# A change to a kernel

A Trainium2 kernel in raw Bass. Each change is traced through the code before it is run; then its result is given, and at the end why.

## The inputs

From the reference program:

~~~python
kernel_name = 'mk_flamingo_gated_d1_seqx_r8_ee8ec2'
~~~

The reference program's inputs, by name, type and shape:

~~~text
x: float32 [32, 128, 128]
ctx_1024: float32 [32, 128, 128]
g_xattn: float32 [1]
g_ffn: float32 [1]
L0_xattn_Wqkv: float32 [128, 384]
L0_xattn_bqkv: float32 [384]
L0_xattn_Wqkv_aux: float32 [128, 384]
L0_xattn_bqkv_aux: float32 [384]
L0_xattn_Wo: float32 [128, 128]
L0_xattn_bo: float32 [128]
L0_xattn_g: float32 [16]
L0_ffn_gate_w: float32 [64, 128]
L0_ffn_gate_bias: float32 [64]
L0_ffn_We_gate: float32 [64, 128, 64]
L0_ffn_We_up: float32 [64, 128, 64]
L0_ffn_We_down: float32 [64, 64, 128]
L0_ffn_Ws_gate: float32 [128, 64]
L0_ffn_Ws_up: float32 [128, 64]
L0_ffn_Ws_down: float32 [64, 128]
~~~

## The kernel

This version passes the check below. Parts that the changes do not touch are left out, as marked.

~~~python
from contextlib import ExitStack
import concourse.bass as bass
from concourse import mybir
F32 = mybir.dt.float32
F32R = mybir.dt.float32r
BF16 = mybir.dt.bfloat16
FP16 = mybir.dt.float16
ALU = mybir.AluOpType
ACT = mybir.ActivationFunctionType
AXX = mybir.AxisListType.X
P = 128
H, DH = 16, 8
# ... lines 13 to 29 left out
E, F = 64, 64
# ... lines 31 to 44 left out
def wait(eng, sem, value):
    if isinstance(value, int) and value <= 0:
        return
    eng.wait_ge(sem, value)
# ... lines 49 to 52 left out
def build(nc, x, ctx, g_xattn, g_ffn, Wqkv, bqkv, Wqkv_aux, bqkv_aux, Wo, bo, g_head,
          gate_w, gate_bias, We_gate, We_up, We_down, Ws_gate, Ws_up, Ws_down, out):
    NB = x.shape[0]
    CH = 2
    TC = CH * P
    base = (nc.sbuf_base + 63) // 64 * 64
    end = nc.sbuf_usable_end
    BODIES = NB // (2 * CH)
    x2d = nc.dram_tensor("x2_scratch", (NB, P, P), F32, kind="Internal").ap()
    q_d = nc.dram_tensor("q_scratch", (NB // CH, PART + 1, P, CH, P), BF16, kind="Internal").ap()
    q0_d = nc.dram_tensor("first_q_scratch", (CH, PART + 1, P, P), BF16, kind="Internal").ap()
    k0_d = nc.dram_tensor("first_k_scratch", (CH, PART + 2, P, 2, P), BF16, kind="Internal").ap()
    k_d = nc.dram_tensor("k_scratch", (NB // CH, PART + 2, P, CH, 2, P), BF16, kind="Internal").ap()
    with ExitStack() as ctx_:
# ... lines 67 to 81 left out
        gw_in = keep("gw_in", [E, P], F32)
        gbias = keep("gbias", [P, E], F32)
        xld = keep("xld", [P, 4, P], F32)
        g_in, xl_in = sem("gate_loaded"), sem("x2_loaded_for_norm")
        NEX = E + 2
        NP = NEX // 2
# ... lines 88 to 94 left out
        cw_in = [sem(f"cwb_loaded{i}") for i in range(2)]
        GP = 3
# ... lines 97 to 100 left out
        gwT = keep("gwT", [P, E], F32)
        wts_d = nc.dram_tensor("wts_scratch", (NB // 4, NEX, 4 * P), F32, kind="Internal").ap()
# ... lines 103 to 127 left out
def attention(nc, sem, m, m_cw, psum, v):
# ... lines 129 to 134 left out
    NEX, NP, gwT, wts_d, cw_in, cwb, GP = (v[n] for n in ("NEX", "NP", "gwT", "wts_d", "cw_in", "cwb", "GP"))
    xhi, xlo = v["xhi0"], v["xlo0"]
    NB, CH, TC = v["NB"], v["CH"], v["TC"]
    gw_in, gbias, xld, g_in, xl_in = v["gw_in"], v["gbias"], v["xld"], v["g_in"], v["xl_in"]
    NC = NB // CH
    BODY = 2 * CH
    LOOPS = NB // BODY
# ... lines 142 to 146 left out
    late = NC - 3
    stack_q, stack_k = [], []
    for i in range(NST):
# ... lines 150 to 152 left out
        if i == late % NST:
            m_late = Map(nc, base, m.at)
        if i == (late + 1) % NST:
            hhi_at = base
        if i == (late + 2) % NST:
# ... lines 158 to 201 left out
    K = 4
    T = K * P
    EPG = E // NG
    f_xn = m_late("f_xn", [P, K, P], F32)
    f_xT = m_late("f_xT", [P, T], F32)
# ... lines 207 to 210 left out
    f_sig = m_late("f_sig", [P, K, E], F32)
# ... lines 212 to 215 left out
    f_masked = m_late("f_masked", [P, K, E], F32)
# ... lines 217 to 220 left out
    f_rep = m_late("f_rep", [P, K, E], F32)
# ... lines 222 to 224 left out
    s_bank, st_bank, o_bank, misc = psum[0:2], psum[2:4], psum[4:6], psum[6:8]
    GR = K * NG
    f_sig_p = s_bank[0][:, 0:K * E]
    f_sc_p = s_bank[0][:, K * E:K * E + 4 * GR].rearrange("p (g e) -> p g e", e=4)
# ... lines 229 to 247 left out
    qk_ev, ka_ev, v_ev = sem("qk_copied"), sem("ka_copied"), sem("v_ready")
# ... lines 249 to 255 left out
    nm_neg, nm_hi, nm_ok, nm_mm, nm_ev = (sem(n) for n in (
        "max_negated", "nmax_hi", "nmax_ready", "nmax_transposed", "nmaxT_ready"))
    neg = misc[1][:, P:P + 4 * HH].rearrange("p (e h) -> p e h", h=HH)
# ... lines 259 to 262 left out
    at_mm, at_ev, wo_mm = sem("att_transposed"), sem("attT_ready"), sem("wo_done")
    xb_ok, x2_ok = sem("xres_biased"), sem("x2_ready")
    x2_st = v["x2_st"]
    cv_hi, cv_lo = sem("weights_hi_ready"), sem("weights_lo_ready")
    fc_ok, fg_mm, fg_ev = sem("first_consts"), sem("gate_w_transposed"), sem("gate_wT_ready")
    fst_ok, fmv_ok, fvar_ok, frs_ok, fxn_ok = (sem(f"first_{n}") for n in ("stats", "mv", "var", "rstd", "xn"))
    fxt_mm, fhi_ok, fxT_ok, flo_ok = (sem(f"first_{n}") for n in ("x2_transposed", "xhi", "xT", "xlo"))
    flg_mm, fe_ok, fs_ok, frt, frd_ok, frw_ok, fwt_mm = (sem(f"first_{n}") for n in (
        "logits", "exponentials", "sigmoids", "route_step", "route_denominators", "route_weights", "weights_turned"))
    warm_ok = sem("silu_table_warm")
    fwt_ev, fwt_st = sem("first_wT_ready"), sem("first_wT_stored")
    x_v = x.rearrange("(n k) t d -> n t k d", k=CH)
    c_v = ctx.rearrange("(n k) t d -> n t k d", k=CH)
    x2_v = x2d.rearrange("(n k) t d -> n t k d", k=CH)
    q_v = q_d.rearrange("n s (d h) c t -> n (s d) (h c t)", d=DH)
    q0_v = q0_d.rearrange("c s (d h) t -> c (s d) (h t)", d=DH)
    k0_v = k0_d.rearrange("c s (d h) a t -> c (s d) (h a t)", d=DH)
    k_v = k_d.rearrange("n s (d h) c a t -> n (s d) (h c a t)", d=DH)
    SPLITS = 1 + CH
    EACH_E = 10
    FIRST_E = E // LOOPS
    LAST_E = E - FIRST_E - EACH_E * (LOOPS - 3)
    wts_v = wts_d.rearrange("c (p two) t -> c two p t", two=2)
# ... lines 286 to 295 stand in the diff
    def pair_lo(q):
        return w_lo[:, :, q, :]
    def pair_hi(q):
        return w_hi[:, q, :, :]
    one = lambda a: a.rearrange("(a n) -> a n", a=1)
    col = lambda a: a.rearrange("(n a) -> n a", a=1)
    def q_of(n):
        own = stack_q[n % NST][:]
        return own if n else own.rearrange("p h c t -> p (h c t)").rearrange("p (c h t) -> p h c t", c=CH, h=HH)
    def k_of(n):
        own = stack_k[n % NST][:]
        return own if n else own.rearrange("p h c a t -> p (h c a t)").rearrange("p (c h a t) -> p h c a t", c=CH, h=HH, a=2)
    def weight_loads(sp):
        sp.dma_start(wqkv[:], v["Wqkv"].rearrange("d (o n) -> d o n", o=3)).then_inc(w_qkv_in, 16)
        sp.dma_start(wqkva[:], v["Wqkv_aux"].rearrange("d (o n) -> d o n", o=3)).then_inc(w_qkv_in, 16)
    def bias_loads(sp):
        turned = lambda a: a.rearrange("(h d a) -> d h a", d=DH, a=1)
        for i, b in enumerate((turned(v["bqkv"][0:P]), turned(v["bqkv"][P:2 * P]), turned(v["bqkv_aux"][P:2 * P]))):
            sp.dma_start(bcol[:, i:i + 1], b, allow_slow_non_contiguous=True).then_inc(c_in, 16)
    def gate_side(eng, a):
        eng.dma_start(gc[:, a:a + 1], v["g_head"].rearrange("(h a b) -> h a b", a=1, b=1).to_broadcast([H, DH, 1])
                      ).then_inc(gate_in, 16)
# ... lines 318 to 320 left out
    def on_sp(sp):
# ... lines 322 to 375 left out
        def expert_weights(g, j):
            if g in (0, LOOPS - 2):
                e0, ne, done = ((0, FIRST_E, w_in[0]), (E - LAST_E, LAST_E, w_in[2]))[g > 0]
# ... lines 379 to 388 left out
        def small_weights(j):
            if j == 0:
                sp.dma_start(gw_in[:], v["gate_w"]).then_inc(g_in, 16)
                sp.dma_start(gbias[:], one(v["gate_bias"]).to_broadcast([P, E])).then_inc(g_in, 16)
# ... lines 393 to 420 left out
        def body(g, last):
            for j in range(2):
# ... lines 423 to 425 left out
                if n + 4 < NC:
                    load_x(n + 4)
                if not last:
# ... lines 429 to 434 left out
                elif not last and j == 0:
                    expert_weights(g, 0)
                    expert_weights(g, 1)
                if not last:
                    load_stack_k(n + 2)
                if n > 0:
                    store_x2(n - 1, 1 - j)
                if n + 3 < NC:
                    store_q(n + 3, 1 - i)
                if g == 0:
                    small_weights(j)
                if g == LOOPS - 2 and j == 0:
                    for t in range(2):
                        sp.wait_ge(x2_st[t], 16)
                    sp.dma_start(xld[:], x2_four[0]).then_inc(xl_in, 16)
        for g in range(LOOPS - 2):
            body(g, False)
        body(LOOPS - 2, False)
        body(LOOPS - 1, True)
        sp.wait_ge(fxn_ok, 2)
        sp.dma_start(xld[:], x2_four[1]).then_inc(xl_in, 16)
        sp.wait_ge(fwt_ev, 1)
        sp.dma_start(wts_d[0], f_wT[:]).then_inc(fwt_st, 16)
        sp.wait_ge(fwt_st, 16)
        sp.wait_ge(lo_ok, SPLITS * NC)
        for i in range(2):
# ... lines 461 to 466 stand in the diff
                             ).then_inc(cw_in[gr], 16)
        store_x2(NC - 1, 1)
    def on_pool(pool):
        pool.memset(ident[:], 0.0).then_inc(ident_step, 1)
        pool.wait_ge(ident_step, 1)
        pool.affine_select(out=ident[:], in_=ident[:], compare_op=ALU.not_equal, fill=1.0, base=0,
                           pattern=[[-1, P]], channel_multiplier=1).then_inc(ident_step, 1)
        pool.wait_ge(ident_step, 2)
        pool.tensor_copy(ident_bf[:], ident[:]).then_inc(ident_ok, 1)
        pool.memset(mhalf[:], -0.5).then_inc(kones_ok, 1)
        pool.memset(ones[:], 1.0).then_inc(kones_ok, 1)
        pool.memset(zero[:], 0.0).then_inc(kones_ok, 1)
        pool.memset(eps[:], EPS).then_inc(kones_ok, 1)
        pool.wait_ge(kones_ok, 4)
        def root(n):
            wait(pool, var_ok, n + 1)
            pool.tensor_tensor(rstd[:], var[:], mhalf[:], ALU.pow).then_inc(rstd_ok, 1)
        def root_and_shift(n):
            wait(pool, mv_ok, n + 1)
            wait(pool, xn_ok, n)
            pool.tensor_tensor(var[:], mv[:, :, 1], eps[:], ALU.add).then_inc(var_eps, 1)
            wait(pool, var_eps, n - 2)
# ... lines 489 to 493 left out
        def split(n, half, c):
            e, i = SPLITS * n + half * (c + 1), n % 2
            at = slice(0, TC) if half == 0 else slice(c * TC, (c + 1) * TC)
# ... lines 497 to 499 left out
            wait(pool, (qk_ev, ka_ev)[half], n + 1)
# ... lines 501 to 514 left out
        def splits(n):
            if 2 < n < NC - 1:
# ... lines 517 to 579 left out
        def body(g, left):
            for j in range(2):
                n, b = 2 * g + j, BODY * g + CH * j
                if 0 < n and b - 1 + CH * NST < NB:
# ... lines 584 to 588 left out
                if n == NC - 2:
                    pool.wait_ge(st_mm, UNITS * b)
                    pool.wait_ge(xb_ok, n + 1)
                    pool.memset(f_wT[E:NEX, :], 1.0).then_inc(fc_ok, 1)
                    pool.wait_ge(fc_ok, 3)
                if left == 1 and j == 1:
# ... lines 595 to 597 left out
                if b + CH * NST < NB:
# ... lines 599 to 601 left out
                if n + 3 < NC:
# ... lines 603 to 607 left out
    def on_act(act):
# ... lines 609 to 611 left out
        act.activation(warm[:], zero[:], ACT.Exp).then_inc(warm_ok, 1)
# ... lines 613 to 628 left out
        def gates():
            act.wait_ge(gate_in, 16 * 6)
            act.activation(ge[:], gc[:], ACT.Exp, scale=-1.0).then_inc(cstep_a, 1)
            act.activation(tg_x[:], tg_x[:], ACT.Tanh).then_inc(tanh_ok, 1)
            act.activation(tg_f[:], tg_f[:], ACT.Tanh).then_inc(tanh_ok, 1)
        def evac_t(n, i):
            wait(act, t_mm, n + 1)
            act.activation(xcT[i][:].rearrange("p a t -> p (a t)"), misc[1][:], ACT.Copy).then_inc(t_ev, 1)
        def copy_qk(n):
            wait(act, qk_mm, n + 1)
            wait(act, lo_ok, SPLITS * n)
            for o, t in ((0, full_q[:]), (1, full_k[:, :, 0, :])):
                ins = act.activation(t, misc[0][:, o * TC:(o + 1) * TC].rearrange("p (c t) -> p c t", c=CH),
                                     ACT.Identity, bias=bcol[:, o:o + 1])
            ins.then_inc(qk_ev, 1)
        def copy_first_ka(n):
            wait(act, ka_mm, n + 1)
            act.activation(full_k[:, :, 1, :], misc[0][:, 0:TC].rearrange("p (c t) -> p c t", c=CH),
                           ACT.Identity, bias=bcol[:, 2:3]).then_inc(ka_ev, 1)
        def copy_v(n, i):
            wait(act, v_mm, n + 1)
            for a in range(2):
                c0 = a * (DH + 1)
                ins = act.activation(V[i][:, a, :, :, c0:c0 + DH],
                                     misc[0][:, a * TC:(a + 1) * TC].rearrange("p (c h d) -> p c h d", h=H, d=DH),
                                     ACT.Copy)
            ins.then_inc(v_ev, 1)
        def shift_rows(b):
            wait(act, nm_ev, b + 1)
            act.dma_start(q_of(b // CH)[SHIFT:SHIFT + 8, :, b % CH, :], nmaxT[:]).then_inc(shift, 16)
        def exps(b, r):
# ... lines 660 to 662 left out
            act.activation(prob[pair % RP][:].rearrange("p u k -> p (u k)"), wide[:], ACT.Exp,
# ... lines 664 to 671 left out
        def copy_o(b, par):
            wait(act, pv_ok, UNITS * (b + 1))
            wait(act, ot_mm, b)
            act.activation(osb[:].rearrange("p u q -> p (u q)"), o_bank[par][:], ACT.Copy).then_inc(o_ev, 1)
        def copy_att(b, par):
            wait(act, at_mm, b + 1)
            wait(act, wo_mm, b)
            act.activation(attT[:].rearrange("p a q -> p (a q)"), o_bank[par][:, 0:2 * P], ACT.Copy).then_inc(at_ev, 1)
        def high_of(q):
            act.activation(pair_hi(q), pair_raw(q), ACT.Copy).then_inc(cv_hi, 1)
        def first_gate():
            act.wait_ge(fg_mm, 1)
            act.activation(gwT[:], misc[0][:, 0:E], ACT.Copy).then_inc(fg_ev, 1)
        def first_norm(half):
            act.wait_ge(frs_ok, 2)
            for k in range(2 * half, 2 * half + 2):
                ins = act.activation(f_xn[:, k, :], xld[:, k, :], ACT.Identity, bias=f_shift[:, k:k + 1],
                                     scale=f_rstd[:, k:k + 1])
            ins.then_inc(fxn_ok, 1)
        def first_operand():
            act.wait_ge(fxt_mm, 1)
            act.activation(xhi[:], misc[0][:], ACT.Copy).then_inc(fhi_ok, 1)
        def first_xT():
# ... lines 695 to 701 stand in the diff
            act.wait_ge(fc_ok, 3)
            act.activation(f_wT[0:E, :], misc[0][0:E, :], ACT.Copy).then_inc(fwt_ev, 1)
        evac_t(0, 0)
        clear_stack_q(0).then_inc(stack_clear, 1)
        clear_stack_q(1).then_inc(stack_clear, 1)
        act.wait_ge(c_in, 16 * 3)
        copy_qk(0)
        evac_t(1, 1)
        copy_first_ka(0)
        gates()
        copy_qk(1)
        copy_first_ka(1)
        act.wait_ge(v_zero, 3)
        copy_v(0, 0)
        evac_t(2, 0)
        clear_last_stack()
        copy_qk(2)
        shift_rows(0)
        def body(g, left):
            last, before_last = left == 0, left == 1
            for k in range(BODY):
                b, n, i, odd = BODY * g + k, 2 * g + k // CH, k // CH, k % CH
                first = b == 0
# ... lines 725 to 730 stand in the diff
                        q = SPLIT_AT.index((n, odd, r))
                        if 2 * q + 1 < E - LAST_E:
                            act.wait_ge(w_in[0], 16 * 4 * (1 + max(0, -((FIRST_E - 2 * q - 2) // EACH_E))))
                        if q == NP - 1:
                            act.wait_ge(w_zero, 3)
                            act.wait_ge(w_in[1], 16 * 3)
# ... lines 737 to 755 stand in the diff
                    if odd and r == 1 and n + 3 < NC:
                        copy_qk(n + 3)
                    if r == 2 and not first:
                        copy_att(b - 1, 1 - odd)
                    if not odd and r == 2 and n + 3 < NC:
                        evac_t(n + 3, 1 - i)
                    if odd and r == 2 and n + 4 < NC:
# ... lines 763 to 769 stand in the diff
        body(LOOPS - 2, 1)
        body(LOOPS - 1, 0)
        act.wait_ge(warm_ok, 1)
        act.activation(warm[:], zero[:], ACT.Silu).then_inc(warm_ok, 1)
        return copy_o, copy_att
    def on_dve(dve):
        nc.vector.memset(nmax[:], 0.0)
        nc.vector.memset(tick[:], 0.0).then_inc(cstep_v, 1)
        def shift_rows_of_k():
            dve.wait_ge(ident_ok, 1)
            by_source = ident[:, SHIFT:SHIFT + 8].rearrange("p (f a s) -> p a f s", f=2, a=2)
            for c in range(4):
                ins = nc.vector.tensor_reduce(kones[:, c:c + 1], by_source[:, c // 2], mybir.AxisListType.XY, ALU.max)
            ins.then_inc(kones_rows, 1)
            dve.wait_ge(kones_rows, 1)
        def clear_stack(i):
            for a in range(2):
                one_col = kones[:, 2 * a:2 * a + 2].bitcast(F32).unsqueeze(1).to_broadcast([P, HH * CH, P // 2])
                ins = nc.vector.tensor_copy(stack_k[i][:].rearrange("p h c a t -> p (h c) a t")[:, :, a, :].bitcast(F32), one_col)
            ins.then_inc(stack_zero, 1)
        def gate_consts():
            dve.wait_ge(cstep_a, 1)
            nc.vector.tensor_scalar(ge[:], ge[:], 1.0, None, ALU.add).then_inc(cstep_v, 1)
            dve.wait_ge(cstep_v, 2)
            nc.vector.reciprocal(gc[:], ge[:]).then_inc(cstep_v, 1)
            dve.wait_ge(cstep_v, 3)
            nc.vector.tensor_scalar(gc[:, 0:1], gc[:, 0:1], -1.0, 1.0, ALU.mult, ALU.add).then_inc(cstep_v, 1)
        def bias_row():
            dve.wait_ge(bo_mm, 1)
            dve.wait_ge(tanh_ok, 2)
            nc.vector.scalar_tensor_tensor(out=bo_row[:], in0=misc[1][:, 0:P], scalar=1.0, in1=bo_row[:],
# ... lines 801 to 843 left out
        def evac_nmax(b):
            wait(dve, nm_mm, b + 1)
            wait(dve, shift, 16 * b)
            nc.vector.tensor_copy(nmaxT[:], misc[1][0:4 * H, 0:P // 2].bitcast(BF16)).then_inc(nm_ev, 1)
        def copy_ka(n):
            wait(dve, ka_mm, n + 1)
            nc.vector.tensor_scalar(full_k[:, :, 1, :], misc[0][:, 0:TC].rearrange("p (c t) -> p c t", c=CH),
                                    bcol[:, 2:3], None, ALU.add).then_inc(ka_ev, 1)
        def normalise(b, par):
# ... lines 853 to 855 left out
            nc.vector.reciprocal(rden[:], o[:, :, DH:2 * DH + 2:DH + 1]).then_inc(rd_ok, 1)
# ... lines 857 to 861 left out
        def residual(b, n, i, odd):
            wait(dve, wo_mm, b + 1)
            wait(dve, xb_ok, n + 1)
            if not odd:
                wait(dve, x2_st[i], 8 * (n - i))
            nc.vector.scalar_tensor_tensor(out=x2[i][:, odd, :], in0=o_bank[odd][:, 0:P], scalar=tg_x[:, 0:1],
                                           in1=xin[n % NX][:, odd, :], op0=ALU.mult, op1=ALU.add).then_inc(x2_ok, 1)
        def first_stats(part):
            if part < 2:
                dve.wait_ge(xl_in, 16)
                for k in range(2 * part, 2 * part + 2):
                    ins = nc.vector.bn_stats(f_stats[:, k, :], xld[:, k, :])
                ins.then_inc(fst_ok, 1)
            else:
                dve.wait_ge(fst_ok, 2)
                for k in range(K):
                    ins = nc.vector.bn_aggr(f_mv[:, k, :], f_stats[:, k, :])
                ins.then_inc(fmv_ok, 1)
                dve.wait_ge(fmv_ok, 1)
                nc.vector.tensor_scalar(f_negm[:], f_mv[:, :, 0], -1.0, None, ALU.mult).then_inc(fvar_ok, 1)
                nc.vector.tensor_scalar(f_var[:], f_mv[:, :, 1], EPS, None, ALU.add).then_inc(fvar_ok, 1)
        def first_lo():
            dve.wait_ge(fhi_ok, 1)
            dve.wait_ge(fxT_ok, 1)
            nc.vector.tensor_tensor(xlo[:], misc[0][:], xhi[:].bitcast(F32), ALU.subtract).then_inc(flo_ok, 1)
        def first_route(part):
            done = lambda k: dve.wait_ge(frt, k)
            tt = nc.vector.tensor_tensor
            sig, sp = f_sig_p, f_sc_p
            halves = lambda t: t.rearrange("p k (g h e) -> p k g h e", g=NG, h=2)
# ... lines 892 to 901 stand in the diff
                    tt(to.rearrange("p (k g) e -> p k g e", k=K), logit[:, :, :, h], bias[:, :, :, h],
                       ALU.add).then_inc(frt, 1)
            if part == 2:
                done(2)
                tt(f_top_p, sp[:, :, 0:2], f_sc_s[:, :, 0:2], ALU.max).then_inc(frt, 1)
                tt(f_top_s[:], sp[:, :, 2:4], f_sc_s[:, :, 2:4], ALU.max).then_inc(frt, 1)
                tt(f_low_p, sp[:, :, 0:2], f_sc_s[:, :, 0:2], ALU.min).then_inc(frt, 1)
                tt(f_low_s[:], sp[:, :, 2:4], f_sc_s[:, :, 2:4], ALU.min).then_inc(frt, 1)
            if part == 3:
                done(6)
                tt(f_mid_b, f_top_p, f_top_s[:], ALU.min).then_inc(frt, 1)
                tt(f_tb_p, f_top_p[:, :, 0:1], f_top_s[:, :, 0:1], ALU.max).then_inc(frt, 1)
                tt(f_tb_s[:], f_top_p[:, :, 1:2], f_top_s[:, :, 1:2], ALU.max).then_inc(frt, 1)
                tt(f_low_b[:], f_low_p, f_low_s[:], ALU.max).then_inc(frt, 1)
            if part == 4:
                done(10)
                tt(f_top_c, f_tb_p, f_tb_s[:], ALU.max).then_inc(frt, 1)
                tt(f_mid_c, f_tb_p, f_tb_s[:], ALU.min).then_inc(frt, 1)
                tt(f_lb_p, f_mid_b[:, :, 0:1], f_low_b[:, :, 0:1], ALU.max).then_inc(frt, 1)
                tt(f_lb_s[:], f_mid_b[:, :, 1:2], f_low_b[:, :, 1:2], ALU.max).then_inc(frt, 1)
            if part == 5:
                done(14)
# ... lines 924 to 928 left out
            if part == 6:
# ... lines 930 to 933 left out
            if part == 7:
# ... lines 935 to 939 left out
            if part == 8:
# ... lines 941 to 951 left out
            if part == 9:
# ... lines 953 to 956 left out
            if part == 10:
# ... lines 958 to 962 left out
            if part == 11:
                done(25)
                nc.vector.scalar_tensor_tensor(out=f_wsel[:].rearrange("p k e -> p (k e)"),
                                               in0=f_rep[:].rearrange("p k e -> p (k e)"), scalar=MARK, in1=sig,
                                               op0=ALU.is_lt, op1=ALU.mult).then_inc(frt, 1)
            if part == 12:
# ... lines 969 to 973 left out
            if part == 13:
                dve.wait_ge(frd_ok, 2)
                nc.vector.reciprocal(f_wsum_p, f_wsum_p).then_inc(frd_ok, 1)
                dve.wait_ge(frd_ok, 3)
                tt(f_wnorm[:], f_wsel[:], f_wsum_p.unsqueeze(2).to_broadcast([P, K, E]), ALU.mult).then_inc(frw_ok, 1)
        def split(n, i, half, c):
            e = SPLITS * n + half * (c + 1)
            at = slice(0, TC) if half == 0 else slice(c * TC, (c + 1) * TC)
# ... lines 982 to 984 left out
            wait(dve, (qk_ev, ka_ev)[half], n + 1)
# ... lines 986 to 1004 left out
        split(1, 1, 0, 0)
        norm(2)
        gate_consts()
        split(1, 1, 1, 0)
        split(1, 1, 1, 1)
        for u in range(UNITS):
            maxima(0, 0, u)
        minus_max(0, 0, 3)
        evac_nmax(0)
        for u in range(AHEAD):
            maxima(1, 1, u)
            if u == 4:
                copy_ka(2)
        def body(g, left):
            last = left == 0
            for k in range(BODY):
                b, n, i, odd = BODY * g + k, 2 * g + k // CH, k // CH, k % CH
                first = b == 0
                one_more, two_more = not (last and k == BODY - 1), not (last and k >= BODY - 2)
                for u in range(UNITS):
                    if u + AHEAD < UNITS:
                        if one_more:
                            maxima(b + 1, 1 - odd, u + AHEAD)
                    elif two_more:
# ... lines 1029 to 1035 stand in the diff
                        norm_mean(3)
                    if u == 3 and first:
                        bias_row()
                    if u == 3 and not first:
                        normalise(b - 1, 1 - odd)
                    if u == 5 and odd and n + 3 < NC:
                        copy_ka(n + 3)
                    if u == 5 and not odd and n + 4 < NC:
                        norm_sums(n + 4)
                    if u == 7 and not first:
                        residual(b - 1, *((n, i, 0) if odd else (n - 1, 1 - i, 1)))
                    if u == 7 and not odd and n + 4 < NC:
# ... lines 1048 to 1054 stand in the diff
                            first_route(part)
        for g in range(LOOPS - 2):
            body(g, 2)
        body(LOOPS - 2, 1)
        body(LOOPS - 1, 0)
        return normalise, residual
    def on_pe(pe):
        def transposes(n, i):
            wait(pe, xn_ok, n + 1)
            wait(pe, x_in[n % NX], 32 * (n // NX + 1))
            for c in range(CH):
                nc.tensor.transpose(misc[1][:, c * P:(c + 1) * P], xn[:, c, :], ident[:])
            for c in range(CH):
                ins = nc.tensor.transpose(misc[1][:, TC + c * P:TC + (c + 1) * P], cin[i][:, c, :], ident[:])
            ins.then_inc(t_mm, 1)
        def project_qk(n, i):
            wait(pe, t_ev, n + 1)
            for o in range(2):
                ins = nc.tensor.matmul(misc[0][:, o * TC:(o + 1) * TC], wqk[:, o, :], xcT[i][:, 0, :],
                                       start=True, stop=True)
            ins.then_inc(qk_mm, 1)
        def project_ka(n, i):
            wait(pe, qk_ev, n + 1)
            nc.tensor.matmul(misc[0][:, 0:TC], wqk[:, 2, :], xcT[i][:, 1, :],
                             start=True, stop=True).then_inc(ka_mm, 1)
        def project_v(n, i, a):
            for c in range(CH):
                o = (a * CH + c) * P
                ins = nc.tensor.matmul(misc[0][:, o:o + P], xcT[i][:, a, c * P:(c + 1) * P],
# ... lines 1084 to 1086 left out
        def scores(b, u, j):
# ... lines 1088 to 1098 left out
            at = slice(*SCORE_ROWS[h // HH])
# ... lines 1100 to 1103 left out
        def shifted(b, u, j):
# ... lines 1105 to 1110 left out
            at = slice(*SHIFTED_ROWS[h // HH])
# ... lines 1112 to 1115 left out
        def weighted(b, par, u, n, i):
            a, h0 = u % 2, (u // 2) * HPU
            if u == 0:
                wait(pe, v_ev, n + 1)
# ... lines 1120 to 1126 left out
            ins.then_inc(pv_ok, 1)
        def turn_o(b, par):
            wait(pe, o_ev, b + 1)
            for r in range(4):
                ins = nc.tensor.transpose(o_bank[par][:, r * P:(r + 1) * P], osb[:, r, :], ident[:])
            ins.then_inc(ot_mm, 1)
        def turn_att(b, par):
            wait(pe, at_ok, b + 1)
            for a in range(2):
                ins = nc.tensor.transpose(o_bank[par][:, a * P:(a + 1) * P], att[:, a].rearrange("q h d -> q (h d)"),
                                          ident[:])
            ins.then_inc(at_mm, 1)
        def out_proj(b, par):
            wait(pe, at_ev, b + 1)
            o = o_bank[par][:, 0:P]
            nc.tensor.matmul(o, attT[:, 0, :], wo[:, 0, :], start=True, stop=False)
            nc.tensor.matmul(o, attT[:, 1, :], wo[:, 1, :], start=False, stop=True).then_inc(wo_mm, 1)
        def turn_max(b):
            wait(pe, nm_ok, b + 1)
            nc.tensor.transpose(misc[1][:, 0:P // 2].bitcast(BF16),
                                nmax[:].rearrange("p e s h -> p (e s h)"), ident_bf[:]).then_inc(nm_mm, 1)
        def first_turn_gate():
            pe.wait_ge(g_in, 32)
# ... lines 1150 to 1169 stand in the diff
            ins.then_inc(fwt_mm, 1)
        def bias_of_v():
            pe.wait_ge(wo_ok, 4)
            pe.wait_ge(kones_ok, 4)
            for half in range(2):
                ins = nc.tensor.matmul(misc[1][:, 0:P], ones[:], wob[:, half, :], start=half == 0, stop=half == 1)
            ins.then_inc(bo_mm, 1)
        pe.wait_ge(ident_ok, 1)
        transposes(0, 0)
        pe.wait_ge(wqk_ok, 3)
        project_qk(0, 0)
        transposes(1, 1)
        project_ka(0, 0)
        pe.wait_ge(ka_ev, 1)
        project_qk(1, 1)
        project_ka(1, 1)
        pe.wait_ge(ka_ev, 2)
        project_v(0, 0, 0)
        project_v(0, 0, 1)
        wait(pe, t_ev, 2)
        transposes(2, 0)
        for u in range(UNITS):
            scores(0, u, 0)
            scores(0, u, 1)
        pe.wait_ge(v_ev, 1)
        project_qk(2, 0)
        turn_max(0)
        for u in range(AHEAD):
            scores(1, u, 0)
            scores(1, u, 1)
            if u == 3:
                project_ka(2, 0)
        def body(g, left):
            last, before_last = left == 0, left == 1
            for k in range(BODY):
                b, n, i, odd = BODY * g + k, 2 * g + k // CH, k // CH, k % CH
# ... lines 1206 to 1211 stand in the diff
                            ahead = (b + 1, u + AHEAD) if one_more else None
                        else:
                            ahead = (b + 2, u + AHEAD - UNITS) if two_more else None
                        shifted(b, u, 0)
                        if ahead:
                            scores(*ahead, 0)
                        shifted(b, u, 1)
                        shifted(b, u, 2)
# ... lines 1220 to 1225 stand in the diff
                        wait(pe, nm_ev, b + 2)
                        bias_of_v()
                    if r == 2 and not odd and n + 3 < NC:
                        wait(pe, nm_ev, b + 2)
                        if first:
                            pe.wait_ge(bo_ok, 1)
                        transposes(n + 3, 1 - i)
                    if r == 2 and odd and n + 3 < NC:
                        project_ka(n + 3, 1 - i)
                    if r == 2 and not first:
                        turn_att(b - 1, 1 - odd)
                    for u in (2 * r, 2 * r + 1):
                        if u >= LAG:
                            weighted(b, odd, u - LAG, n, i)
                        elif not first:
                            weighted(b - 1, 1 - odd, u + UNITS - LAG, n if odd else n - 1, i if odd else 1 - i)
# ... lines 1242 to 1266 stand in the diff
        body(LOOPS - 2, 1)
        body(LOOPS - 1, 0)
        for u in range(LAG):
            weighted(NB - 1, 1, u + UNITS - LAG, NC - 1, 1)
        return turn_o, turn_att, out_proj
    late_tiles = dict(xn=f_xn, xT=f_xT, wT=f_wT, stats=f_stats, mv=f_mv, var=f_var, rstd=f_rstd, mhalf=f_mhalf,
                      sc_s=f_sc_s, top_s=f_top_s, low_s=f_low_s, low_b=f_low_b, tb_s=f_tb_s, lb_s=f_lb_s,
                      low_c=f_low_c, low_d=f_low_d, pen_s=f_pen_s, gs=f_gs, gtop=f_gtop, grest=f_grest,
                      masked=f_masked, best=f_best, rep=f_rep, wsum=f_wsum, negm=f_negm, nshift=f_shift)
    return dict(late_tiles=late_tiles, hhi_at=hhi_at, hlo_at=hlo_at, mid_at=mid_at, x_at=x_at, cin_at=cin_at,
                xcT_at=xcT_at, fwt_ev=fwt_ev, fwt_st=fwt_st, x2_ok=x2_ok, attention_sp=on_sp, attention_pool=on_pool,
                attention_act=on_act, attention_dve=on_dve, attention_pe=on_pe)
def experts(nc, sem, psum, v):
    tick = v["tick"]
    x2d, out, ident, tg_f = v["x2d"], v["out"], v["ident"], v["tg_f"]
    w_lo, w_hi = v["w_lo"], v["w_hi"]
    gwT, wts_d = v["gwT"], v["wts_d"]
    NEX, NP, NB = v["NEX"], v["NP"], v["NB"]
    gbias, xl_in, cw_in, cwb, GP = v["gbias"], v["xl_in"], v["cw_in"], v["cwb"], v["GP"]
    K = 4
    T = K * P
    NCH = NB // K
    LOOPS = NCH // 2
    LAG = 4
    GROUPS = NP // GP
    EPG = E // NG
# ... lines 1293 to 1317 left out
    g_bank, u_bank, y_bank, misc = psum[0:2], [psum[2], psum[3], psum[6]], psum[4:6], psum[7]
    GR = K * NG
    sig_at = [b[:, 0:K * E] for b in y_bank]
    sc_p = [b[:, K * E:K * E + 4 * GR].rearrange("p (g e) -> p g e", e=4) for b in y_bank]
    def spare(first, n):
        return misc[:, first * GR:(first + n) * GR].rearrange("p (g e) -> p g e", e=n)
    top_p, low_p, mid_b = spare(0, 2), spare(2, 2), spare(4, 2)
    tb_p, lb_p, top_c, mid_c, pen_p = (spare(6 + n, 1) for n in range(5))
    wsum_p = misc[:, 11 * GR:11 * GR + K]
# ... lines 1327 to 1343 left out
    def on_sp(sp):
# ... lines 1345 to 1354 left out
        def load_cwb(c, gr, slot):
            wait(sp, h_ok, NP * c + GP * (gr - 1))
            for half in range(2):
                sp.dma_start(cwb[slot][half * F:(half + 1) * F, :, :],
                             wts_v[c][half][GP * gr:GP * (gr + 1)].unsqueeze(0).to_broadcast([F, GP, T])
                             ).then_inc(cw_in[slot], 16)
# ... lines 1361 to 1363 left out
        for i in range(2):
            sp.wait_ge(v["x2_st"][i], 16 * (NB // 4))
        load_res(0)
        def body(g, last):
            for j in range(2):
                c = 2 * g + j
                first = isinstance(c, int) and c == 0
                more = not (last and j == 1)
                for gr in range(2, GROUPS):
                    load_cwb(c, gr, (GROUPS * j + gr) % 2)
                    if gr == F_GROUP:
# ... lines 1375 to 1377 left out
                        if not last:
                            load_norm(c + 2)
                if more:
                    store_w(c + 1)
                    for gr in range(2):
                        load_cwb(c + 1, gr, (GROUPS * (j + 1) + gr) % 2)
# ... lines 1384 to 1390 left out
    def on_pool(pool):
# ... lines 1392 to 1397 left out
        def hidden(n, q, j, g):
            slot = (GROUPS * j + q // GP) % 2
            wait(pool, a_ok, n + 1)
            if q % GP == 0:
                wait(pool, cw_in[slot], 32 * (GROUPS * g + (GROUPS * j + q // GP) // 2 + 1))
# ... lines 1403 to 1405 left out
        def body(g, last):
            for j in range(2):
                c = 2 * g + j
                for q in range(NP):
                    hidden(NP * c + q, q, j, g)
                    if q == P_ROOT and not (last and j == 1):
# ... lines 1412 to 1416 left out
    def on_act(act, copy_o, copy_att):
# ... lines 1418 to 1424 left out
        def operands(c, i):
            wait(act, xt_mm, c)
            wait(act, u_mm, NP * (c - 1))
            act.activation(xhi[i][:], misc[:], ACT.Copy).then_inc(xhi_ok, 1)
            wait(act, lg_mm, c - 1)
            act.activation(xT[:], misc[:], ACT.Copy).then_inc(xT_ok, 1)
        def sigmoids(c, i):
            wait(act, lg_mm, c)
            wait(act, y_ev, c - 1)
            if isinstance(c, int) and c == 1:
                act.wait_ge(x2_ok, NB)
            act.activation(sig_at[i], misc[:, 0:K * E], ACT.Sigmoid).then_inc(sig_ok, 1)
        def evac_w(c):
# ... lines 1438 to 1441 left out
            act.activation(wT[0:E, :], misc[0:E, :], ACT.Copy).then_inc(wt_ev, 1)
# ... lines 1443 to 1454 left out
        def body(g, last):
            for j in range(2):
                c = 2 * g + j
                first = isinstance(c, int) and c == 0
                more = not (last and j == 1)
                for q in range(NP):
                    n, k = NP * c + q, NP * j + q
                    if first and q == 0:
                        copy_o(NB - 1, 1)
                    if first and q == 1:
                        copy_att(NB - 1, 1)
# ... lines 1466 to 1470 left out
                    if more:
# ... lines 1472 to 1486 left out
    def on_dve(dve, normalise, residual):
        def norm_stats(c, part):
            if part < 2:
                if part == 0:
                    wait(dve, xl_in, 16 * (c + 1))
                for k in range(2 * part, 2 * part + 2):
                    ins = nc.vector.bn_stats(stats[:, k, :], xld[:, k, :])
                ins.then_inc(st_ok, 1)
            if part == 2:
# ... lines 1496 to 1503 left out
        def oper_lo(c, i):
# ... lines 1505 to 1507 left out
            nc.vector.tensor_tensor(xlo[i][:], misc[:], xhi[i][:].bitcast(F32), ALU.subtract).then_inc(xlo_ok, 1)
        def route(c, i, part):
            done = lambda k: wait(dve, rt, R_STEPS * (c - 1) + k)
            tt = nc.vector.tensor_tensor
            sig, sp = sig_at[i], sc_p[i]
            halves = lambda t: t.rearrange("p k (g h e) -> p k g h e", g=NG, h=2)
            if part == 0:
                wait(dve, sig_ok, c)
                logit = sig.rearrange("p (k g h e) -> p k g h e", k=K, g=NG, h=2)
                bias = gbias[:].unsqueeze(1).to_broadcast([P, K, E]).rearrange("p k (g h e) -> p k g h e", g=NG, h=2)
# ... lines 1518 to 1520 left out
            if part == 1:
# ... lines 1522 to 1526 left out
            if part == 2:
# ... lines 1528 to 1532 left out
            if part == 3:
# ... lines 1534 to 1538 left out
            if part == 4:
# ... lines 1540 to 1545 left out
            if part == 5:
# ... lines 1547 to 1550 left out
            if part == 6:
# ... lines 1552 to 1556 left out
            if part == 7:
# ... lines 1558 to 1568 left out
            if part == 8:
# ... lines 1570 to 1573 left out
            if part == 9:
# ... lines 1575 to 1580 left out
            if part == 10:
                done(25)
                nc.vector.scalar_tensor_tensor(out=wsel[:].rearrange("p k e -> p (k e)"),
                                               in0=rep[:].rearrange("p k e -> p (k e)"), scalar=MARK, in1=sig,
                                               op0=ALU.is_lt, op1=ALU.mult).then_inc(rt, 1)
            if part == 11:
# ... lines 1587 to 1591 left out
            if part == 12:
                wait(dve, rd_ok, 3 * (c - 1) + 2)
                nc.vector.reciprocal(wsum_p, wsum_p).then_inc(rd_ok, 1)
                wait(dve, rd_ok, 3 * (c - 1) + 3)
                wait(dve, wt_mm, c - 1)
                tt(wnorm[:], wsel[:], wsum_p.unsqueeze(2).to_broadcast([P, K, E]), ALU.mult).then_inc(w_ok, 1)
# ... lines 1598 to 1606 left out
        def finish(c, c2, i):
# ... lines 1608 to 1610 left out
            nc.vector.scalar_tensor_tensor(out=osb[i][:].rearrange("p k d -> p (k d)"), in0=misc[:],
                                           scalar=tg_f[:, 0:1], in1=x2c[:].rearrange("p k d -> p (k d)"),
                                           op0=ALU.mult, op1=ALU.add).then_inc(out_ok, 1)
        def body(g, last):
            for j in range(2):
                c = 2 * g + j
                first = isinstance(c, int) and c == 0
                more = not (last and j == 1)
                for q in range(NP):
                    n, k = NP * c + q, NP * j + q
                    if first and q == 0:
                        normalise(NB - 1, 1)
                    act_up(n, k)
                    if first and q == 1:
                        residual(NB - 1, NB // 2 - 1, 1, 1)
# ... lines 1626 to 1629 left out
                    if more:
# ... lines 1631 to 1643 left out
    def on_pe(pe, turn_o, turn_att, out_proj):
        def turn_x(c):
            wait(pe, xn_ok, c)
            for k in range(K):
                ins = nc.tensor.transpose(misc[:, k * P:(k + 1) * P], xn[:, k, :], ident[:])
            ins.then_inc(xt_mm, 1)
        def logits(c):
            wait(pe, xT_ok, c)
            wait(pe, xlo_ok, c)
            for k in range(K):
                ins = nc.tensor.matmul(misc[:, k * E:(k + 1) * E], xT[:, k * P:(k + 1) * P], gwT[:],
# ... lines 1655 to 1660 left out
        def turn_w(c):
            for k in range(K):
                ins = nc.tensor.transpose(misc[0:E, k * P:(k + 1) * P], wnorm[:, k, :], ident[:])
            ins.then_inc(wt_mm, 1)
        def turn_y(c):
            wait(pe, y_ev, c + 1)
            for k in range(K):
                ins = nc.tensor.transpose(misc[:, k * P:(k + 1) * P], ysb[:, k * P:(k + 1) * P], ident[:])
            ins.then_inc(yt_mm, 1)
        def three(bank, w, mh, ml, first, last):
            nc.tensor.matmul(bank, w[0], mh, start=first, stop=False)
            nc.tensor.matmul(bank, w[1], mh, start=False, stop=False)
            return nc.tensor.matmul(bank, w[0], ml, start=False, stop=last)
# ... lines 1674 to 1684 left out
        def body(g, last):
            for j in range(2):
                c = 2 * g + j
                first = isinstance(c, int) and c == 0
                more = not (last and j == 1)
                for q in range(NP):
                    n, k = NP * c + q, NP * j + q
                    if q == P_WT and more:
# ... lines 1693 to 1696 left out
                    if first and q == 0:
                        turn_o(NB - 1, 1)
                    if first and q == 1:
                        turn_att(NB - 1, 1)
                    if first and q == 2:
                        out_proj(NB - 1, 1)
                    if q == LAG and isinstance(c, int) and c < 2:
                        pe.wait_ge(x2_ok, NB - 1 + c)
# ... lines 1705 to 1710 left out
                    if q == F_TURN and not first:
                        if more:
                            wait(pe, sig_ok, c + 1)
                        turn_y(c - 1)
                    if more:
# ... lines 1716 to 1752 left out
~~~

## The check

Each version is built for the chip and then run in the instruction-level simulator with its race detector on. The run must end, and the outputs must be finite and agree with the reference within bounds. A version can fail by a data race, a semaphore race, a deadlock, NaN or inf, wrong values, a read of memory that it has not written, or a refusal by the build. The simulator fills memory that was never written with NaN and refuses most reads of bytes that still belong to an earlier tile.

## Change 1, to the kernel above

~~~diff
--- before.py
+++ after.py
@@ -286,10 +286,11 @@
     x2_four = x2d.rearrange("(c k) t d -> c t k d", k=K)
     SPLIT_FROM, LIGHT = 2, NC - 3
     SPLIT_AT = ([(n, c, 0) for n in range(SPLIT_FROM, LIGHT) for c in range(CH)]
-                + [(n, c, r) for n in range(LIGHT, NC - 1) for c in range(CH) for r in (0, 3)]
-                + [(NC - 1, 0, 1), (NC - 1, 0, 2), (NC - 1, 1, 0)])
+                + [(LIGHT, c, r) for c in range(CH) for r in (0, 3)]
+                + [(NC - 2, 0, 0), (NC - 2, 1, 0), (NC - 2, 1, 3), (NC - 1, 0, 1), (NC - 1, 0, 2), (NC - 1, 0, 3), (NC - 1, 1, 0)])
     assert len(SPLIT_AT) == NP
-    ROUTE_AT = {(2, 1): (0,), (2, 3): (1, 2), (2, 4): (3, 4, 5), (2, 5): (6, 7), (2, 6): (8, 9), (2, 7): (10, 11), (3, 0): (12, 13)}
+    ROUTE_AT = {(2, 1): (0, 1 / 4), (2, 2): (2 / 4,), (2, 3): (3 / 4, 1), (2, 4): (2, 3), (2, 5): (4, 5), (2, 6): (6, 7),
+                (2, 7): (8, 9), (3, 0): (10,), (3, 1): (11, 12), (3, 2): (13,)}
     STATS_AT = ((2, 5), (2, 7), (3, 1))
     def pair_raw(q):
         return w_raw[:, :, q, :]
@@ -461,6 +462,8 @@
             sp.wait_ge(q_st[i], 32 * (NC // 2 - 1 + i))
             sp.wait_ge(k_st[i], 32 * (NC // 2 - 1 + i))
         for gr in range(2):
+            if gr == 1:
+                sp.wait_ge(cw_in[0], 32)
             for half in range(2):
                 sp.dma_start(cwb[gr][half * F:(half + 1) * F, :, :],
                              wts_v[0][half][GP * gr:GP * (gr + 1)].unsqueeze(0).to_broadcast([F, GP, T])
@@ -695,7 +698,7 @@
             act.activation(f_xT[:], misc[0][:], ACT.Copy).then_inc(fxT_ok, 1)
         def first_exp():
             act.wait_ge(flg_mm, 1)
-            act.activation(f_sig[:].rearrange("p k e -> p (k e)"), misc[0][:, 0:K * E], ACT.Exp,
+            act.activation(f_sig[:].rearrange("p k e -> p (k e)"), misc[1][:, 0:K * E], ACT.Exp,
                            scale=-1.0).then_inc(fe_ok, 1)
         def first_wT():
             act.wait_ge(fwt_mm, 1)
@@ -725,6 +728,8 @@
                 more = not (last and i == 1)
                 for r in range(ROUNDS):
                     exps(b, r)
+                    if r == 1 and not (last and k == BODY - 1):
+                        shift_rows(b + 1)
                     if r == 0 and not first:
                         copy_o(b - 1, 1 - odd)
                     if (n, odd, r) in SPLIT_AT:
@@ -737,19 +742,9 @@
                         if q == (E - LAST_E) // 2:
                             act.wait_ge(w_in[2], 16 * 4)
                         high_of(q)
-                    if r == 0 and not (last and k == BODY - 1):
-                        shift_rows(b + 1)
-                    if last and k == 0:
-                        if r < 2:
-                            first_norm(r)
-                        if r == 3:
-                            first_operand()
-                            first_xT()
-                    if last and k == 1 and r == 1:
-                        first_exp()
                     if first and r == 1:
                         norm(3)
-                    if (odd, r) == ((1, 3) if last else (0, 1)) and more:
+                    if (odd, r) == (0, 3) and more:
                         if first:
                             act.wait_ge(v_zero, 6)
                         copy_v(n + 1, (i + 1) % 2)
@@ -763,7 +758,15 @@
                         norm(n + 4)
                     if before_last and k == 3 and r == 3:
                         first_gate()
-                    if last and k == 3 and r == 2:
+                    if last and k == 0 and r >= 2:
+                        first_norm(r - 2)
+                    if last and k == 1 and r == 1:
+                        first_operand()
+                    if last and k == 1 and r == 2:
+                        first_xT()
+                    if last and k == 2 and r == 0:
+                        first_exp()
+                    if last and k == 3 and r == 3:
                         first_wT()
         for g in range(LOOPS - 2):
             body(g, 2)
@@ -892,10 +895,14 @@
             if part == 0:
                 dve.wait_ge(fe_ok, 1)
                 nc.vector.tensor_scalar(sig, f_sig[:].rearrange("p k e -> p (k e)"), 1.0, None, ALU.add).then_inc(fs_ok, 1)
+            if 0 < part < 1:
                 dve.wait_ge(fs_ok, 1)
-                nc.vector.reciprocal(sig, sig).then_inc(fs_ok, 1)
+                cols = slice(int(4 * part - 1) * E, int(4 * part) * E)
+                nc.vector.reciprocal(sig[:, cols], sig[:, cols]).then_inc(fs_ok, 1)
             if part == 1:
-                dve.wait_ge(fs_ok, 2)
+                dve.wait_ge(fs_ok, 4)
+                nc.vector.reciprocal(sig[:, 3 * E:], sig[:, 3 * E:]).then_inc(fs_ok, 1)
+                dve.wait_ge(fs_ok, 5)
                 logit = sig.rearrange("p (k g h e) -> p k g h e", k=K, g=NG, h=2)
                 bias = gbias[:].unsqueeze(1).to_broadcast([P, K, E]).rearrange("p k (g h e) -> p k g h e", g=NG, h=2)
                 for h, to in ((0, sp), (1, f_sc_s[:])):
@@ -1029,7 +1036,7 @@
                         maxima(b + 2, odd, u + AHEAD - UNITS)
                     if u == UNITS - AHEAD - 1 and one_more:
                         minus_max(b + 1, 1 - odd, min(n + 3 + odd, NC))
-                    if u == 1 and one_more:
+                    if u == (2 if last or (left == 1 and k == 3) else 1) and one_more:
                         evac_nmax(b + 1)
                     if u == 1 and first:
                         norm_sums(3)
@@ -1048,7 +1055,7 @@
                         norm_mean(n + 4)
                     if left == 1 and (k, u) in STATS_AT:
                         first_stats(STATS_AT.index((k, u)))
-                    if last and k == 0 and u == 7:
+                    if last and k == 2 and u == 0:
                         first_lo()
                     if last and k >= 2:
                         for part in ROUTE_AT.get((k, u), ()):
@@ -1150,20 +1157,20 @@
             pe.wait_ge(v_ev, NC - 1)
             nc.tensor.transpose(misc[0][:, 0:E], gw_in[:], ident[0:E, 0:E]).then_inc(fg_mm, 1)
         def first_turn_x():
-            pe.wait_ge(fg_ev, 1)
+            pe.wait_ge(v_ev, NC)
             pe.wait_ge(fxn_ok, 2)
             for k in range(K):
                 ins = nc.tensor.transpose(misc[0][:, k * P:(k + 1) * P], f_xn[:, k, :], ident[:])
             ins.then_inc(fxt_mm, 1)
         def first_logits():
             pe.wait_ge(fxT_ok, 1)
-            pe.wait_ge(flo_ok, 1)
+            wait(pe, nm_ev, NB - 1)
             for k in range(K):
-                ins = nc.tensor.matmul(misc[0][:, k * E:(k + 1) * E], f_xT[:, k * P:(k + 1) * P], gwT[:],
+                ins = nc.tensor.matmul(misc[1][:, k * E:(k + 1) * E], f_xT[:, k * P:(k + 1) * P], gwT[:],
                                        start=True, stop=True)
             ins.then_inc(flg_mm, 1)
         def first_turn_w():
-            pe.wait_ge(v_ev, NC)
+            pe.wait_ge(flo_ok, 1)
             pe.wait_ge(frw_ok, 1)
             for k in range(K):
                 ins = nc.tensor.transpose(misc[0][0:E, k * P:(k + 1) * P], f_wnorm[:, k, :], ident[:])
@@ -1206,6 +1213,7 @@
                 first, second = b == 0, b < 2
                 more = not (last and i == 1)
                 one_more, two_more = not (last and k == BODY - 1), not (last and k >= BODY - 2)
+                late = last or (before_last and k == BODY - 1)
                 for r in range(ROUNDS):
                     for u in (2 * r, 2 * r + 1):
                         if u + AHEAD < UNITS:
@@ -1220,6 +1228,11 @@
                         if ahead:
                             scores(*ahead, 1)
                         shifted(b, u, 3)
+                    if r == 1 and late and one_more:
+                        wait(pe, nm_ev, b + 1)
+                        if b == NB - 2:
+                            pe.wait_ge(fe_ok, 1)
+                        turn_max(b + 1)
                     if r == 1 and not first:
                         turn_o(b - 1, 1 - odd)
                     if r == 1 and first:
@@ -1242,25 +1255,24 @@
                     if r == 0 and odd and n + 3 < NC:
                         wait(pe, v_ev, n + 2)
                         project_qk(n + 3, 1 - i)
-                    if (odd, r) == ((1, 2) if last else (0, 0)) and more:
+                    if (odd, r) == (0, 0) and more:
                         if last:
-                            pe.wait_ge(fe_ok, 1)
-                        else:
-                            wait(pe, ka_ev, min(n + 3, NC))
+                            pe.wait_ge(fg_ev, 1)
+                        wait(pe, ka_ev, min(n + 3, NC))
                         project_v(n + 1, (i + 1) % 2, 0)
                         project_v(n + 1, (i + 1) % 2, 1)
-                    if r == 0 and one_more:
+                    if r == 0 and one_more and not late:
                         wait(pe, nm_ev, b + 1)
                         turn_max(b + 1)
                     if r == 3 and not first:
                         out_proj(b - 1, 1 - odd)
                     if before_last and k == 3 and r == 2:
                         first_turn_gate()
-                    if last and k == 0 and r == 2:
+                    if last and k == 1 and r == 0:
                         first_turn_x()
-                    if last and k == 1 and r == 0:
+                    if last and k == 1 and r == 3:
                         first_logits()
-                    if last and k == 3 and r == 1:
+                    if last and k == 3 and r == 2:
                         first_turn_w()
         for g in range(LOOPS - 2):
             body(g, 2)
~~~

### Trace

1. The hunks in order.
   - `SPLIT_AT`: the entries for n = NC-2 and NC-1 move.
   - `ROUTE_AT`: the routing spreads over more slots, with fractional parts 1/4, 2/4 and 3/4.
   - SP: a `cw_in[0]` wait of 32 before the second `cwb` group.
   - ACT `first_exp`: reads `misc[1][:, 0:K*E]` instead of `misc[0]`.
   - ACT body: `shift_rows` moves to r 1, `copy_v` to (0,3), and the first_* calls move.
   - DVE `first_route`: the reciprocal is cut into four pieces.
   - DVE body: `evac_nmax` goes to u 2 in late blocks, and `first_lo` to k 2, u 0.
   - PE: `first_turn_x` waits `v_ev` NC, `first_logits` writes `misc[1]`, and `first_turn_w` waits `flo_ok`.
   - PE body: a late `turn_max` at r 1, `project_v` at (0,0), and the first_* calls move.

2. Does `SPLIT_AT` keep its length? The old tail was 8 + 3 = 11 entries. The new one is 4 + 7 = 11, in execution order. The assert against `NP` holds.

3. Do the reciprocal pieces cover `sig`? Part 1/4 gives columns 0:E, 2/4 gives E:2E, 3/4 gives 2E:3E, and part 1 takes `3 * E:` of 4E. `fs_ok` goes 1 (the add), 2, 3, 4, then 5. Part 1 waits for 4 and then 5, so every count is met, all increments coming from DVE. The order (2,1), (2,2), (2,3) is ascending. Closed.

4. The SP wait: group 0 issues two DMAs of 16 on `cw_in[0]`, so 32 is reached. It closes.

5. Can the moved calls deadlock? In the last body b runs from NB-4 to NB-1.
   - k 0: PE `project_v` at r 0 waits `fg_ev`, set by ACT in the previous body at k 3, r 3. ACT `copy_v` at k 0, r 3 makes `v_ev` NC. `first_norm` at r 2 and 3 makes `fxn_ok` 2.
   - k 1: PE `first_turn_x` at r 0 uses both. ACT `first_operand` at r 1 and `first_xT` at r 2 follow, then PE `first_logits` at r 3.
   - k 2: ACT `first_exp` at r 0, DVE `first_lo` at u 0, and PE `turn_max(NB-1)` at r 1 behind `fe_ok`. DVE `evac_nmax` at u 2 follows, then ACT `shift_rows(NB-1)` at r 1.
   - k 3: PE `first_turn_w` at r 2, ACT `first_wT` at r 3. Route part 13 sits at (3,2).
   The printed waits form no cycle.

6. Is `misc[0]` safe? `first_turn_x` waits `v_ev` NC, so the last V projection has been evacuated. `first_xT` and `first_lo` read it, and `first_turn_w` overwrites it only after `flo_ok`; that wait and `fxT_ok` inside `first_lo` cover both readers. Closed.

7. What else lives in `misc[1]` columns 0:K*E? With K = 4 and E = 64 that is 0:256. `turn_max` writes `misc[1][:, 0:P // 2]`, and `neg = misc[1][:, P:P + 4 * HH]` starts at column 128, inside the range. Both belong to the row-maximum work, which still runs for block NB-1.

8. `turn_max` against the logits: before the logits PE executes `wait(pe, nm_ev, NB - 1)`, so `evac_nmax(NB-2)` has read the previous transpose. After them, `if b == NB - 2: pe.wait_ge(fe_ok, 1)` holds `turn_max(NB-1)` until the Exp has read. This half closes.

9. Is the scratch `neg` for block NB-1 held in the same way? DVE calls `minus_max(b + 1, ...)` at `u == UNITS - AHEAD - 1` with `one_more`, so for b = NB-2 this is k 2. In the passing code `evac_nmax` at u 1 waits on a `turn_max` that waits `nm_ok`, which the maximum chain must supply. Therefore `minus_max` stands at u 0 or u 1. The printed DVE body places it after `maxima` and before `first_lo` and the route block of the same u.

10. Which waits precede that write on DVE? The only consumer of `fe_ok` on DVE is route part 0 at (2,1), after `minus_max` in program order. `first_lo` at u 0 waits `fhi_ok` and `fxT_ok`, and `fxT_ok` is what the logits themselves wait for, so it says nothing about the Exp. The body of `minus_max` is left out. It is unchanged, and its printed third argument `min(n + 3 + odd, NC)` matches a count of evacuated transposes. The old logits lay in `misc[0]`, so the old kernel needed no order there against `fe_ok`.

11. Could the scores imply the order? `maxima(NB-1, 7)` needs scores that PE issues in k 2, after `first_logits`. The Trainium skill states that matmuls complete in program order, so the logits are complete before DVE writes `neg`. The reader is the trouble. On ACT, `first_exp` stands in k 2, r 0 behind `exps(NB-2, 0)`, `copy_o(NB-3)` and a possible `high_of`. The scores for unit 7 interleave with the `shifted` matmuls of r 0 that `exps(NB-2, 0)` consumes, so nothing makes them follow the Exp.

12. Trace of the collision. PE finishes the logits in `misc[1]` 0:256 and goes on to the shifted scores and `scores(NB-1, ...)`. DVE takes the maxima and enters `minus_max`, writing `neg` from column 128. ACT meanwhile runs `exps` and `copy_o`, then reads columns 0:256 after waiting only for `flg_mm`. No increment joins the two in either direction. The DVE write can replace logits of token group k = 2 (columns 128:192) before they are read. Both engines also touch one bank across all quadrants, which the Trainium skill's PSUM page calls a collision for any two different engines.

13. Remaining places: `copy_v` at (0,3) is still ahead of the odd block's `project_qk`, which waits `v_ev` n+2. `shift_rows` at r 1 follows a later `evac_nmax` without a cycle. `sig` in `s_bank[0]` is still first written at (2,1), after the last `maxima`.

14. Weighing: the unordered write of `neg` against the Exp's read of `misc[1]` stands in the printed order, on every schedule. Damaged routing values would be its consequence, met later. The forecast is a data race on `misc[1]` between DVE and ACT; the reservation is the unseen body of `minus_max`.

Verdict before the run: it fails with a data race (chance of passing: 14 in 100).

### Result

The version failed with a data race.

~~~text
PsumBankConflict: PSUM bank conflict (core 0): Activation READ(bank4) and the earlier DVE WRITE(bank4) both use PSUM bank 7, partitions 0-31, and nothing orders them: the earlier instruction is DVE instruction #604 and engine Activation is only synchronized with DVE instructions through #600.
Prior Instruction I-6569 : DVE TensorScalarPtr wait:S[xcT_ready]>=16 out=[dt.float32@bank4_set+1664:[[2048, 128], [1, 32]]] in=[dt.float32@mx1_104_set:[[32, 128], [1, 32]], -1] op0=AluOpType.mult reverse0=False op1=AluOpType.bypass reverse1=False apply_transpose=False is_tensor_scalar_addr=False is_scalar_tensor_tensor=False is_tensor_tensor_scan=False negate_second_output=False  update:S[max_negated]++1
Current Instruction I-3677 : ACT Activation wait:S[first_logits]>=1 out=[dt.float32@f_sig_132_set:[[256, 128], [1, 256]]] in=[dt.float32@bank4_set+1536:[[2048, 128], [1, 256]], 0, -1, 0] func=ActivationFunctionType.Exp  update:S[first_exponentials]++1
~~~

## Trying a fix

Steps 9 to 12 found this: DVE #604, the `max_negated` write of `neg` at +1664, meets the Exp reading 256 columns from +1536 in bank 7; ACT knows DVE only through #600. DVE must wait for `fe_ok` before block NB-1's `minus_max`, its only printed call there.

~~~diff
--- before.py
+++ after.py
@@ -1035,4 +1035,6 @@
                     elif two_more:
                         maxima(b + 2, odd, u + AHEAD - UNITS)
+                    if last and k == BODY - 2 and u == UNITS - AHEAD - 1:
+                        dve.wait_ge(fe_ok, 1)
                     if u == UNITS - AHEAD - 1 and one_more:
                         minus_max(b + 1, 1 - odd, min(n + 3 + odd, NC))
~~~

The wait puts the Exp's completion before the `neg` write. The Exp needs the logits from PE k 1, r 3, and on ACT only `exps(NB-2, 0)` and `copy_o(NB-3)` ahead of it, which PE round 0 supplies without `minus_max(NB-1)`, so no cycle shows. `fe_ok` reaches exactly 1. The remaining risk is another bank conflict or overlapping tile in left-out lines that this first fault hid; a pass is more likely. Chance of passing: 77 in 100.

The patched version passed the check.

The run confirms that the DVE wait before `minus_max(NB-1)` closes the fault without a deadlock; the patched version was not run on a chip. It cures rather than quiets: the Exp's read now precedes the write of `neg`. Given up is the overlap of DVE's work from that call on with the Exp and with the ACT work ahead of it in that round; the change's hunks all stay. The forecast's "PE round 0 supplies" depends on `LAG`, whose value in `attention` is left out, but the printed order bounds it: `turn_o(b - 1, ...)` at r 1 waits for the `copy_o` that needs all of block b - 1's `weighted` units, and it stands before the `weighted` calls of r 1, so the last of those units is issued by round 0.

## Why change 1 failed

The deciding rule is that the same 32-partition quadrant of a PSUM bank must not be used by two engines without an order between them. It comes from the check's message and from the Trainium skill's PSUM page. Before the change the logits lay in `misc[0]` and `neg` in `misc[1]`, so no order between the Exp and `minus_max` was needed.

A chip could be harmed: the PSUM page lists ScalarE and VectorE on one bank and quadrant at once as `PSUM_COLLISION` with wrong data, and an early write of `neg` would also replace logits.

The trace in hindsight. Steps 9 to 12 decided it and hold, and step 8 rightly found PE's transpose held. Two details are off. Step 11's possible `high_of` at k 2, r 0 cannot occur, since the new `SPLIT_AT` has no (NC - 1, 0, 0). Step 6 leaves out a third reader of `misc[0]`, `first_operand`, which `fhi_ok` inside `first_lo` covers. In step 12, token group k = 2 is columns 128 to 191, of which `neg` covers 128 to 159. Step 10 had to leave the body of `minus_max` unseen; the message settles it: the writing instruction itself waits only for `xcT_ready`, and nothing orders it with the Exp. Step 13's claim that `sig` comes "after the last `maxima`" holds by step 9: in k 2 the last `maxima` stands in the same u as `minus_max`, 0 or 1, ahead of the route block. The patched version's pass agrees with it, as with step 5's finding of no cycle.

To carry over. When a tile moves into a PSUM bank that holds another computation's scratch, check each access that another engine makes to that bank and quadrant, reads included and at any columns, for an order against the moved tile's writer and readers. Here the later write of the scratch needed a wait on the moved tile's last reader; a wait that comes after the scratch write does not cover it.
